# A change to a kernel

A Trainium2 kernel in raw Bass. Each change is traced through the code before it is run; then its result is given, and at the end why.

## The inputs

From the reference program:

~~~python
kernel_name = 'mk_flamingo_gated_d1_seqx_r8_b4b61e'
~~~

The reference program's inputs, by name, type and shape:

~~~text
x: float32 [16, 128, 128]
ctx_2048: float32 [16, 128, 256]
mask_BxS2_fk1: float32 [16, 128]
g_xattn: float32 [1]
g_ffn: float32 [1]
L0_xattn_W_src: float32 [256, 256]
L0_xattn_b_src: float32 [256]
L0_xattn_W_tgt: float32 [128, 128]
L0_xattn_b_tgt: float32 [128]
L0_xattn_W_out: float32 [128, 256]
L0_xattn_b_out: float32 [128]
L0_ffn_w1: float32 [8, 352, 128]
L0_ffn_w2: float32 [8, 128, 352]
L0_ffn_w3: float32 [8, 352, 128]
L0_ffn_new_w1: float32 [1, 352, 128]
L0_ffn_new_w2: float32 [1, 128, 352]
L0_ffn_new_w3: float32 [1, 352, 128]
L0_ffn_gate_weight: float32 [8, 128]
L0_ffn_new_gate_weight: float32 [1, 128]
L0_ffn_gate_bias: float32 [1]
~~~

## The kernel

This version passes the check below. Parts that the changes do not touch are left out, as marked.

~~~python
from contextlib import ExitStack
import concourse.bass as bass
from concourse import mybir
ALU = mybir.AluOpType
ACT = mybir.ActivationFunctionType
AX = mybir.AxisListType
F32 = mybir.dt.float32
BF16 = mybir.dt.bfloat16
I32 = mybir.dt.int32
F32R = mybir.dt.float32r
P = 128
NB = 16
D = 128
FC = 2
H, HD = 8, 16
HP = 32
UN = 4
NG = NB // UN
GT = UN * P
NE, HID = 9, 352
CH = [0, 128, 224]
NC = len(CH)
KH_POOL, KH_DVE = 1, 2
HH, RH = H // 2, P // 2
NT = 2 * NB + NE - 1
TR = 8
PARTS = [slice(0, 4), slice(4, 8), slice(8, 12), slice(12, 14), slice(14, 16)]
RW = D + 2
C_ID, C_WEIGHT = D, D + 1
CAP = NB * P + P
EARLY = (TR, TR)
TILES = EARLY + (NT - sum(EARLY),)
PACK, SHIFT = TR // 2, NE
NOWHERE = 1 << 20
SCALE = HD ** -0.5
MASKED = -1.0e30
LN_EPS = 1e-5
TOP_EPS = 1e-20
KNEE = 8.0
FLOOR = -88.72
STRETCH = 1024.0
CONSTS = {"ident": P, "head_rows": HH, "experts": NE, "rows_below": P, "first_rows": NE, "first_ids": 2 * UN, "nowhere": 1}
ROW_CONSTS = {"first_tiles": NE, "experts_upto": NE * NE, "tiles": NT, "digits": NT}
ROUNDER = 1.5 * 2.0 ** 23
NCTX, WARM = 3, 24
def build(nc, x, ctxT, mask, maskT, g2, consts, row_consts, w_srcT, b_src, w_tgtT, b_tgt, w_outT, b_out,
          w13T, w2T, gateT, gate_b, x_rows, y_rows, out):
    with ExitStack() as ctx:
        def sb(name, shape, dt=F32):
            return ctx.enter_context(nc.sbuf_tensor(name, shape, dt))
        def ps(name, shape):
            return ctx.enter_context(nc.psum_tensor(name, shape, F32))
        def sem(name):
            return ctx.enter_context(nc.semaphore(name))
# ... lines 55 to 85 left out
        GZ = UN * NE
# ... lines 87 to 97 left out
        stage = sb("stage", [P, 2, 2, UN, RW])
        in_tiles, tile_count, tiles_of = sb("in_tiles", [1, NE]), sb("tile_count", [1, NE]), sb("tiles_of", [1, NE])
        upto, end, jump = sb("upto", [1, NE, NE]), sb("end", [1, NE]), sb("jump", [1, NE])
        reach, step_of, used = sb("reach", [1, NE + 1]), sb("step_of", [1, NE]), sb("used", [1, NE + 1])
        jumped, row_f, row_of = sb("jumped", [1, NT, NE]), sb("row_f", [1, NT]), sb("row_of", [1, NT], I32)
        passed, expert_f = sb("passed", [1, NT, NE]), sb("expert_f", [1, NT])
        digits, packed_f = sb("digits", [1, NT]), sb("packed_f", [1, NT // PACK])
        experts_packed = sb("experts_packed", [1, NT // PACK + 1], I32)
        pads = sb("pads", [P, NE, RW])
        ids_in = sb("ids_in", [P, TR], I32)
        xg, xg_high, xg_low, ids, zero = sb("xg", [P, TR, RW]), sb("xg_high", [P, 2, P], F32R), sb("xg_low", [P, 2, P], F32R), sb("ids", [P, TR], I32), sb("zero", [P, 1], I32)
        flat = [t[:].rearrange("p a h t -> p (a h t)") for t in (probs, probsT)]
        gated, hid = (flat[0][:, i * 2 * HID:(i + 1) * 2 * HID].rearrange("p (r h) -> p r h", r=2) for i in range(2))
        hidT = flat[1][:, 0:2 * NC * P].rearrange("p (r c t) -> p r c t", r=2, c=NC)
        yt = flat[1][:, 2 * NC * P:2 * NC * P + TR * D].rearrange("p (r d) -> p r d", r=TR)
        kheads = sb("kheads", [P, HH, NB * P])
        ys = kheads[:].rearrange("p h t -> p (h t)")[:, 0:2 * NB * D].rearrange("p (b c d) -> p b c d", b=NB, c=2)
        w13_high, w13_low = sb("w13_high", [P, NE, 2, HID], F32R), sb("w13_low", [P, NE, 2, HID], F32R)
        with ExitStack() as projections:
            mask_b, ctx_r, xn1, xn1T, kT = (projections.enter_context(nc.sbuf_tensor(n, shape, F32)) for n, shape in (
                ("mask_b", [P, NB * P]), ("ctx_r", [P, NCTX, FC, GT]), ("xn1", [P, 2, UN, D]), ("xn1T", [P, 2, GT]), ("kT", [P, 2, GT])))
        w2 = sb("w2", [P, NE, NC, D])
        score_ps = ps("score_ps", [P, 2, H, P])
        pt_ps = ps("pt_ps", [P, 2, UN, P])
        ps_a, ps_b = ps("ps_a", [P, GT]), ps("ps_b", [P, GT])
        bank = [score_ps[:, i // 2, UN * (i % 2):UN * (i % 2) + UN, :] for i in range(4)]
        bank += [pt_ps[:, 0, :, :], pt_ps[:, 1, :, :]]
        bank = [b.rearrange("p a t -> p (a t)") for b in bank] + [ps_a[:, :], ps_b[:, :]]
        ld_src, ld_first, ld_bias, ld_out, ld_mask, ld_gate, ld_row = (sem(n) for n in (
            "ld_src", "ld_first", "ld_bias", "ld_out", "ld_mask", "ld_gate", "ld_row"))
        ld_res = sem("ld_res")
        ones_set = sem("ones_set")
        ld_x = [sem(f"ld_x{n}") for n in range(NG)]
        ld_ctx, ld_msk = [sem(f"ld_ctx{n}") for n in range(NG)], [sem(f"ld_msk{n}") for n in range(NG)]
        ld_w2, st_pad = sem("ld_w2"), sem("st_pad")
        ld_w13 = [sem(f"ld_w13_{n}") for n in range(NE // 3)]
        st_rows = [sem(f"st_rows{n}") for n in range(UN)]
        ld_tile = [sem(f"ld_tile{n}") for n in range(TR)]
        st_last = [sem(f"st_last{n}") for n in range(UN)]
        st_y = [sem(f"st_y{n}") for n in range(TR)]
        ld_y = [sem(f"ld_y{n}") for n in range(len(PARTS))]
        x2_stored, x2_back, st_out = sem("x2_stored"), sem("x2_back"), sem("st_out")
        dve_chain, act_chain, pool_set, table_chain = sem("dve_chain"), sem("act_chain"), sem("pool_set"), sem("table_chain")
        scaled_w = sem("scaled_w")
        stats1, var1, rstd1, ln1 = sem("stats1"), sem("var1"), sem("rstd1"), sem("ln1")
        scale1 = sem("scale1")
        xn1_turned, xn1_copied = sem("xn1_turned"), sem("xn1_copied")
        v_mm, k_mm, q_mm, r_mm = sem("v_mm"), sem("k_mm"), sem("q_mm"), sem("r_mm")
        v_done, k_done, q_done, r_done = sem("v_done"), sem("k_done"), sem("q_done"), sem("r_done")
        kh_pool, kh_dve, kh_act, res_done, bias_set = sem("kh_pool"), sem("kh_dve"), sem("kh_act"), sem("res_done"), sem("bias_set")
        v_set, scores, lessened, prob = (sem(n) for n in ("v_set", "scores", "lessened", "prob"))
        pt_a, pt_b, pt_copied, pv, o_copied = sem("pt_a"), sem("pt_b"), sem("pt_copied"), sem("pv"), sem("o_copied")
        o_turned, rdened, normed, ul_turned, ul_copied = (sem(n) for n in ("o_turned", "rdened", "normed", "ul_turned", "ul_copied"))
        o_mm, x2_done, eps_added, var2, rstd2, ln2 = (sem(n) for n in (
            "o_mm", "x2_done", "eps_added", "var2", "rstd2", "ln2"))
        lg_mm, lg_kept, lg_ready, sig_exp, route_chain = (sem(n) for n in (
            "lg_mm", "lg_kept", "lg_ready", "sig_exp", "route_chain"))
        ids_cast, ids_copied, kept, w_high, w_low = sem("ids_cast"), sem("ids_copied"), sem("kept"), sem("w_high"), sem("w_low")
        pad_set, chosen, ranked, ranks_kept, weighed, label_set, rows_known, table_set = (sem(n) for n in (
            "pad_set", "chosen", "ranked", "ranks_kept", "weighed", "label_set", "rows_known", "table_set"))
        x_turned, x_high, x_low, h1_mm, h3_mm, silu_done, hid_done = (sem(n) for n in (
            "x_turned", "x_high", "x_low", "h1_mm", "h3_mm", "silu_done", "hid_done"))
        hid_turned, hid_copied, y_mm, y_done, y_added = (sem(n) for n in ("hid_turned", "hid_copied", "y_mm", "y_done", "y_added"))
        last_copied = sem("last_copied")
        block = ctx.enter_context(nc.Block())
        def turns(step):
            for k in range(NB + 1):
                step(k, k % UN, k // UN)
        def routed(k, r, at):
            group, rest = divmod(k - at, UN)
            return group if r == at % UN and 0 <= group < NG else None
        def on(k, lag):
            return 0 <= k - lag < NB
        def after(b, n):
            return b >= n
        def tile_turns(eng, step, between):
            for k in range(sum(EARLY)):
                step(k, k % TR, k // TR)
                between(k)
            with eng.Fori(sum(EARLY) // TR, NT // TR) as i:
                for r in range(TR):
                    step(i * TR + r, r, i)
            for k in range(NT, NT + 3):
                step(k, k % TR, k // TR)
        def has(k, lag):
            return not isinstance(k, int) or 0 <= k - lag < NT
        def is_last(t):
            return isinstance(t, int) and t == NT - 1
        @block.sync
        def _(sp):
            def load_x(n):
                sp.dma_start(xs[:, n * UN:(n + 1) * UN, :], x[n * UN:(n + 1) * UN].rearrange("b t d -> t b d")).then_inc(ld_x[n], 16)
            def load_ctx(j):
                cols = slice(j * GT, (j + 1) * GT)
                sp.dma_start(ctx_r[:, j % NCTX, :, :], ctxT[:, :, cols]).then_inc(ld_ctx[j], 16)
            def load_mask(j):
                cols = slice(j * GT, (j + 1) * GT)
                sp.dma_start(mask_b[:, cols], mask[cols].partition_broadcast(P)).then_inc(ld_msk[j], 16)
            def load_w13(n):
                sp.dma_start(w13_low[:, 3 * n:3 * n + 3].bitcast(F32), w13T[3 * n:3 * n + 3].rearrange("e p a b -> p e a b")).then_inc(ld_w13[n], 16)
            load_x(0)
            load_ctx(0)
            sp.dma_start(w_src[:], w_srcT).then_inc(ld_src, 16)
            sp.dma_start(cst[:], consts).then_inc(ld_first, 16)
            sp.dma_start(w_tgt[:], w_tgtT).then_inc(ld_first, 16)
            load_mask(0)
            load_ctx(1)
            load_mask(1)
            load_x(2)
            load_ctx(2)
            load_mask(2)
            sp.dma_start(gate_w[:], gateT).then_inc(ld_gate, 16)
            sp.dma_start(gate_bb[:], gate_b.partition_broadcast(P)).then_inc(ld_gate, 16)
            load_w13(0)
            load_x(3)
            sp.wait_ge(r_mm, 2 + NG - NCTX)
            load_ctx(3)
            load_mask(3)
            load_w13(1)
            load_w13(2)
            sp.dma_start(row_cst[:], row_consts).then_inc(ld_row, 16)
            sp.wait_ge(pad_set, 2)
            sp.dma_start(x_rows[NE * CAP:NE * CAP + P], pads[:, 0, :]).then_inc(st_pad, 16)
            sp.dma_start(x_rows[0:NE * CAP].rearrange("(p n r) w -> p n (r w)", p=P, r=NE),
                         pads[:].rearrange("p r w -> p (r w)").unsqueeze(1).to_broadcast([P, CAP // P, NE * RW])).then_inc(st_pad, 16)
            sp.wait_ge(scores, 2 * UN + 1)
            sp.dma_start(w2[:], w2T.rearrange("e p a b -> p e a b")).then_inc(ld_w2, 16)
            out_tok = out.rearrange("b t d -> (b t) d").rearrange("(p n) d -> p n d", p=P)
            for n in range(len(EARLY)):
                if n == 1:
                    sp.wait_ge(x2_done, NB * 2 - 1)
                    sp.dma_start(out.rearrange("b t d -> t b d"), xs[:]).then_inc(x2_stored, 16)
                sp.wait_ge(rows_known, n + 1)
                for p in range(UN):
                    sp.wait_ge(st_rows[p], (NG - len(EARLY) + n) * 32)
                for r in range(TR):
                    if n >= 1:
                        sp.wait_ge(ids_cast, (n - 1) * TR + r + 1)
                        sp.wait_ge(y_done, (n - 1) * TR + r + 1)
                    row = sp.value_load(row_of[0:1, n * TR + r:n * TR + r + 1], min_val=0, max_val=NE * CAP)
                    sp.dma_start(xg[:, r, :], x_rows[bass.ds(row, P), :]).then_inc(ld_tile[r], 16)
            sp.wait_ge(rows_known, len(TILES))
            for p in range(UN):
                sp.wait_ge(st_last[p], 32)
            with sp.Fori(len(EARLY), NT // TR) as i:
                for r in range(TR):
                    sp.wait_ge(ids_cast, i * TR + (r + 1 - TR))
                    sp.wait_ge(y_done, i * TR + (r + 1 - TR))
                    row = sp.value_load(row_of[0:1, bass.ds(i * TR + r, 1)], min_val=0, max_val=NE * CAP)
                    sp.dma_start(xg[:, r, :], x_rows[bass.ds(row, P), :]).then_inc(ld_tile[r], 16)
            sp.wait_ge(x2_stored, 16)
            sp.wait_ge(ln2, NB)
            sp.dma_start(xs[:], out_tok).then_inc(x2_back, 16)
            for r in range(TR):
                sp.wait_ge(st_y[r], (NT // TR) * 16)
            y_tok = y_rows.rearrange("(p n c) d -> p n c d", p=P, c=2)
            sp.wait_ge(x2_back, 16)
            for g, here in enumerate(PARTS):
                sp.dma_start(ys[:, here, :, :], y_tok[:, here, :, :]).then_inc(ld_y[g], 16)
            for g, here in enumerate(PARTS):
                sp.wait_ge(y_added, 2 * g + 2)
                sp.dma_start(out_tok[:, here, :], xs[:, here, :]).then_inc(st_out, 16)
            sp.wait_ge(st_out, 16 * len(PARTS))
        @block.scalar
        def _(act):
            act.dma_start(b_val[:], b_src[D:2 * D].partition_broadcast(P)).then_inc(ld_bias, 16)
            act.dma_start(gates[:], g2.partition_broadcast(P)).then_inc(ld_out, 16)
            act.dma_start(w_out[:], w_outT).then_inc(ld_out, 16)
            act.dma_start(b_key[:], b_src[0:D].rearrange("(p o) -> p o", o=1)).then_inc(ld_bias, 16)
            act.dma_start(b_qry[:], b_tgt.rearrange("(p o) -> p o", o=1)).then_inc(ld_bias, 16)
            act.dma_start(xs[:, UN:2 * UN, :], x[UN:2 * UN].rearrange("b t d -> t b d")).then_inc(ld_x[1], 16)
            act.dma_start(b_res[:], b_out.partition_broadcast(P)).then_inc(ld_res, 16)
            act.dma_start(mask_t[:], maskT).then_inc(ld_mask, 16)
            def norm(j):
                act.wait_ge(rstd1, j + 1)
                if j >= 2:
                    act.wait_ge(xn1_turned, j - 1)
                for b in range(UN):
                    at = j * UN + b
                    last = nc.scalar.activation(xn1[:, j % 2, b, :], xs[:, at, :], ACT.Identity, scale=rs1[:, at:at + 1], bias=off1[:, at:at + 1])
                last.then_inc(ln1, 1)
            def high(e):
                act.wait_ge(ld_w13[e // 3], 16)
                nc.scalar.copy(w13_high[:, e], w13_low[:, e].bitcast(F32)).then_inc(w_high, 1)
            norm(0)
            def scale_out():
                act.wait_ge(ld_out, 2 * 16)
                nc.scalar.activation(tgates[:], gates[:], ACT.Tanh).then_inc(act_chain, 1)
                act.wait_ge(act_chain, 1)
                nc.scalar.activation(w_outg[:], w_out[:], ACT.Copy, scale=tgates[:, 0:1]).then_inc(scaled_w, 1)
            def scale_bias():
                act.wait_ge(ld_res, 16)
                nc.scalar.activation(b_resg[:], b_res[:], ACT.Copy, scale=tgates[:, 0:1]).then_inc(scaled_w, 1)
# ... lines 291 to 308 left out
            def exps(k, r, half):
                act.wait_ge(lessened, 2 * k + half + 1)
                if after(k, 2):
                    act.wait_ge(pt_b, k - 1)
                for h in range(half * UN, (half + 1) * UN):
                    last = nc.scalar.activation(probs[:, r % 2, h, :], score_ps[:, r % 2, h, :], ACT.Exp,
                                                bias=less[:, r % 2, h:h + 1])
                last.then_inc(prob, 1)
# ... lines 317 to 341 left out
            def sigmoid_exps(g):
                act.wait_ge(lg_ready, g + 1)
                if g >= 1:
                    act.wait_ge(weighed, g)
                nc.scalar.activation(sigs[:], logits[:], ACT.Exp, scale=-1.0).then_inc(sig_exp, 1)
            def turned_back(k):
                act.wait_ge(ul_turned, k - 1)
                if k >= 4:
                    act.wait_ge(o_mm, min(k - 3, NB))
                low, high = 0 if on(k, 2) else 1, 2 if on(k, 3) else 1
                nc.scalar.copy(ulT[:, k % 2, low:high, :], ps_b[:, low * P:high * P].rearrange("p (a t) -> p a t", a=high - low)).then_inc(ul_copied, 1)
            turns(step)
            nc.scalar.preload_act_table(ACT.Silu)
            def tile(k, r, i):
                if has(k, 0):
                    act.wait_ge(x_turned, k + 1)
                    if not isinstance(k, int) or k >= 2:
                        act.wait_ge(h3_mm, k - 1)
                    nc.scalar.copy(xg_high[:, r % 2, :], bank[6][:, 0:P]).then_inc(x_high, 1)
                if has(k, 1):
                    t, q = k - 1, (r - 1) % 2
                    act.wait_ge(h1_mm, t + 1)
                    if not isinstance(t, int) or t >= 2:
                        act.wait_ge(hid_done, t - 1)
                    nc.scalar.activation(gated[:, q, :], bank[q][:, 0:HID], ACT.Silu).then_inc(silu_done, 1)
                if has(k, 3):
                    t, place = k - 3, (r - 3) % TR
                    turn = i if r >= 3 else i - 1
                    act.wait_ge(y_mm, t + 1)
                    if not isinstance(k, int) or t >= TR:
                        act.wait_ge(st_y[place], turn * 16)
                    nc.scalar.activation(yt[:, place, :], bank[1 if is_last(t) else 5][:, 0:D], ACT.Copy, scale=xg[:, place, C_WEIGHT:C_WEIGHT + 1]).then_inc(y_done, 1)
                if has(k, 2) and not is_last(k - 2):
                    t, q = k - 2, r % 2
                    act.wait_ge(hid_turned, t + 1)
                    if not isinstance(t, int) or t >= 2:
                        act.wait_ge(y_mm, t - 1)
                    nc.scalar.copy(hidT[:, q, :, :], bank[4][:, 0:NC * P].rearrange("p (c t) -> p c t", c=NC)).then_inc(hid_copied, 1)
            def between(k):
                if k == 0:
                    turned_back(NB + 1)
                if k == 2:
                    turned_back(NB + 2)
                if k == 3:
                    sigmoid_exps(NG - 1)
                    nc.scalar.preload_act_table(ACT.Silu)
            tile_turns(act, tile, between)
        @block.gpsimd
        def _(pool):
# ... lines 391 to 396 left out
            nc.gpsimd.memset(pads[:], 0.0).then_inc(pad_set, 1)
            pool.wait_ge(pad_set, 1)
            nc.gpsimd.memset(v_cur[:], 0.0).then_inc(pool_set, 1)
            pool.wait_ge(pool_set, 1)
            def rstd(j):
                here = slice(j * UN, (j + 1) * UN)
                pool.wait_ge(var1, j + 1)
                nc.gpsimd.tensor_tensor(rs1[:, here], ve1[:, here], minus_half[:], ALU.pow).then_inc(scale1, 1)
                nc.gpsimd.tensor_tensor(less1[:, here], mv1[:, here, 0], minus_one[:], ALU.mult).then_inc(scale1, 1)
                pool.wait_ge(scale1, 2 * j + 2)
                nc.gpsimd.tensor_tensor(off1[:, here], less1[:, here], rs1[:, here], ALU.mult).then_inc(rstd1, 1)
            rstd(0)
            pool.wait_ge(ld_first, 2 * 16)
            nc.gpsimd.tensor_copy(pads[:, :, C_ID], part["nowhere"].to_broadcast([P, NE])).then_inc(pad_set, 1)
            rstd(1)
            pool.wait_ge(scaled_w, 2)
            for j in range(NG):
                pool.wait_ge(k_done, j + 2)
                for h in range(KH_POOL):
                    last = nc.gpsimd.tensor_tensor(kheads[:, h, j * GT:(j + 1) * GT], kT[:, j % 2, :],
                                                   head_rows[:, h:h + 1].to_broadcast([P, GT]), ALU.mult)
                last.then_inc(kh_pool, 1)
                if j + 2 < NG:
                    rstd(j + 2)
                pool.wait_ge(r_done, j + 2)
                here = xs[:, j * UN:(j + 1) * UN, :]
                nc.gpsimd.tensor_tensor(here, here, b_resg[:].unsqueeze(1).to_broadcast([P, UN, D]), ALU.add).then_inc(res_done, 1)
            def step(k, r, i):
                group, place = divmod(k - 2 * UN - 1, UN)
                if on(k, 3):
                    rstd2_of(k - 3)
                if group >= 0:
                    scatter(group, place, 0)
                if on(k, 3):
                    keep(k - 3)
                if on(k, 0):
                    if after(k, UN):
                        pool.wait_ge(pv, k - UN + 1)
                    nc.gpsimd.tensor_tensor(v_cur[:, r, :, 0:HD + 1], vals[:, k, :, :], factors[:, k:k + 1, :].to_broadcast([P, H, HD + 1]), ALU.mult).then_inc(v_set, 1)
                if group >= 0:
                    scatter(group, place, 1)
            def keep(b):
                par, place = b // UN % 2, b % UN
                pool.wait_ge(ln2, b + 1)
                nc.gpsimd.tensor_copy(stage[:, par, 1, place, 0:D], stage[:, par, 0, place, 0:D]).then_inc(kept, 1)
            def rstd2_of(b):
                q = b % 2
                pool.wait_ge(var2, b + 1)
                nc.gpsimd.tensor_scalar(ve2[:, q:q + 1], mv2[:, q, 1:2], LN_EPS, None, ALU.add).then_inc(eps_added, 1)
                pool.wait_ge(eps_added, b + 1)
                nc.gpsimd.tensor_tensor(rs2[:, q:q + 1], ve2[:, q:q + 1], minus_half[:, 0:1], ALU.pow).then_inc(rstd2, 1)
            def scatter(g, p, c):
                par = g % 2
                pool.wait_ge(label_set, g + 1)
                if g == 0 and p == 0:
                    pool.wait_ge(st_pad, 2 * 16)
                pool.wait_ge(kept, g * UN + p + 1)
                pool.indirect_dma_start(x_rows[:, :], bass.IndirectOffsetOnAxis(ap=slot[:, par, c, p:p + 1], axis=0), stage[:, par, c, p, :], None,
                                        bounds_check=last_slot, oob_is_err=False).then_inc(st_rows[p] if g < NG - 1 else st_last[p], 16)
            pool.wait_ge(v_done, NG + 1)
            pool.wait_ge(q_done, NG + 1)
            pool.wait_ge(bias_set, 2)
            last_slot = pool.to_reg(NE * CAP - 1)
            turns(step)
            last_row = pool.to_reg(2 * NB * P - 1)
            def tile(k, r):
                for t in {NT - 2: (k, k + 1), NT - 1: ()}.get(k, (k,)):
                    at = t % TR
                    pool.wait_ge(ids_cast, t + 1)
                    nc.gpsimd.tensor_tensor(ids[:, at:at + 1], ids_in[:, at:at + 1], zero[:], ALU.add).then_inc(ids_copied, 1)
                    pool.wait_ge(ids_copied, t + 1)
                pool.wait_ge(y_done, k + 1)
                pool.indirect_dma_start(y_rows[:, :], bass.IndirectOffsetOnAxis(ap=ids[:, r:r + 1], axis=0), yt[:, r, :], None,
                                        bounds_check=last_row, oob_is_err=False).then_inc(st_y[r], 16)
            def scatter_landed(g, p):
                scatter(g, p, 0)
                pool.wait_ge(st_rows[p] if g < NG - 1 else st_last[p], g * 32 + 16 if g < NG - 1 else 16)
                scatter(g, p, 1)
                pool.wait_ge(st_rows[p] if g < NG - 1 else st_last[p], g * 32 + 32 if g < NG - 1 else 32)
            rstd2_of(NB - 2)
            scatter(NG - 2, 0, 0)
            keep(NB - 2)
            scatter(NG - 2, 0, 1)
            rstd2_of(NB - 1)
            scatter(NG - 2, 1, 0)
            keep(NB - 1)
            scatter(NG - 2, 1, 1)
            scatter_landed(NG - 2, 2)
            scatter_landed(NG - 2, 3)
            for k in range(NT):
                tile(k, k % TR)
                if k == 3:
                    for p in range(UN):
                        scatter_landed(NG - 1, p)
        @block.vector
        def _(dve):
            links = [0]
            def link(ins):
                links[0] += 1
                ins.then_inc(dve_chain, 1)
                dve.wait_ge(dve_chain, links[0])
            for s, places in ((v_done, 1), (k_done, 1), (q_done, 1), (r_done, 1), (xn1_copied, 1), (kh_pool, 2), (kh_act, 2)):
                dve.sem_inc(s, places)
            nc.vector.memset(qT[:, NB * P:(NB + 1) * P], 0.0)
            nc.vector.memset(logits[:, GZ:GZ + 1], KNEE).then_inc(r_mm, 2)
            def stats(j):
                dve.wait_ge(ld_x[j], 16)
                for b in range(j * UN, (j + 1) * UN):
                    nc.vector.bn_stats(st1[:, b, :], xs[:, b, :]).then_inc(stats1, 1)
                dve.wait_ge(stats1, (j + 1) * UN)
                for b in range(j * UN, (j + 1) * UN):
                    last = nc.vector.bn_aggr(mv1[:, b, :], st1[:, b, :])
                link(last)
                here = slice(j * UN, (j + 1) * UN)
                nc.vector.tensor_scalar(ve1[:, here], mv1[:, here, 1], LN_EPS, None, ALU.add).then_inc(var1, 1)
            def mask_bias(j):
                cols = slice(j * GT, (j + 1) * GT)
                nc.vector.tensor_scalar(bias_b[:, cols], mask_b[:, cols], 0.0, MASKED, ALU.is_equal, ALU.mult).then_inc(bias_set, 1)
            def from_consts():
                dve.wait_ge(ld_mask, 16)
                dve.wait_ge(ld_first, 2 * 16)
                nc.vector.tensor_copy(factors[:, :, 0:HD], mask_t[:].unsqueeze(2).to_broadcast([P, NB, HD]))
                nc.vector.tensor_scalar(factors[:, :, HD:HD + 1], mask_t[:].unsqueeze(2), 0.0, None, ALU.not_equal).then_inc(bias_set, 1)
                nc.vector.tensor_copy(rows_below[:], part["rows_below"])
                nc.vector.tensor_copy(placed[:, 1, UN, :], part["first_rows"])
                nc.vector.memset(reach[:], 0.0)
                nc.vector.memset(used[:], 0.0)
                nc.vector.memset(experts_packed[:, NT // PACK:], 0)
            stats(0)
            dve.wait_ge(ld_bias, 3 * 16)
            def low(e):
                dve.wait_ge(w_high, e + 1)
                nc.vector.tensor_tensor(w13_low[:, e], w13_low[:, e].bitcast(F32), w13_high[:, e].bitcast(F32), ALU.subtract).then_inc(w_low, 1)
            def spread(j):
                dve.wait_ge(k_done, j + 2)
                for h in range(KH_POOL, KH_DVE):
                    last = nc.vector.tensor_scalar(kheads[:, h, j * GT:(j + 1) * GT], kT[:, j % 2, :], head_rows[:, h:h + 1], None, ALU.mult)
                last.then_inc(kh_dve, 1)
# ... lines 535 to 562 left out
            LINKS = {"clamp": 1, "keys": 4, "choose": 3, "weigh": 4, "place": 2}
            def route_link(g, stage_name, ins):
                route_links[stage_name] = route_links.get(stage_name, 0) + 1
                before = sum(n for name, n in LINKS.items() if list(LINKS).index(name) < list(LINKS).index(stage_name))
                ins.then_inc(route_chain, 1)
                dve.wait_ge(route_chain, g * sum(LINKS.values()) + before + route_links[stage_name])
            def clamp(g):
                route_links.clear()
                dve.wait_ge(lg_kept, g + 1)
                nc.vector.tensor_scalar(logits[:, 0:GZ], z[:], FLOOR, None, ALU.max).then_inc(lg_ready, 1)
                route_link(g, "clamp", nc.vector.tensor_scalar(key[:].rearrange("p b e -> p (b e)"), z[:], FLOOR, KNEE, ALU.max, ALU.min))
                assert route_links["clamp"] == LINKS["clamp"]
            def make_keys(g):
                route_links.clear()
                dve.wait_ge(sig_exp, g + 1)
                route_link(g, "keys", nc.vector.tensor_scalar(sigs[:], sigs[:], 1.0, None, ALU.add))
                route_link(g, "keys", nc.vector.reciprocal(sigs[:], sigs[:]))
                knee = sigs[:, GZ:GZ + 1]
                route_link(g, "keys", nc.vector.tensor_scalar(over[:], sigs[:, 0:GZ], knee, knee, ALU.max, ALU.subtract))
                flat_key = key[:].rearrange("p b e -> p (b e)")
                route_link(g, "keys", nc.vector.scalar_tensor_tensor(flat_key, over[:], STRETCH, flat_key, ALU.mult, ALU.add))
                assert route_links["keys"] == LINKS["keys"]
            def choose(g):
                route_links.clear()
                for b in range(UN):
                    last = nc.vector.max(top[:, b, :], key[:, b, :])
                route_link(g, "choose", last)
                for b in range(UN):
                    last = nc.vector.max_index(top_at[:, b, :], top[:, b, :], key[:, b, :])
                route_link(g, "choose", last)
                last = nc.vector.tensor_tensor(choices[:], part["experts"].unsqueeze(1).unsqueeze(1).to_broadcast([P, 2, UN, NE]),
                                               top_at[:, :, 0:2].rearrange("p b c -> p c b").unsqueeze(3).to_broadcast([P, 2, UN, NE]), ALU.is_equal)
                route_link(g, "choose", last)
                assert route_links["choose"] == LINKS["choose"]
                if g >= 1:
                    dve.wait_ge(ranked, g)
                nc.vector.tensor_tensor(both[:], choices[:, 0, :, :], choices[:, 1, :, :], ALU.add).then_inc(chosen, 1)
            def of_choices(v):
                return v.unsqueeze(1).to_broadcast([P, 2, GZ])
            flat_choices, flat_of, flat_slots = (t[:].rearrange("p c b e -> p c (b e)") for t in (choices, chosen_of, slots_of))
            def weigh(g):
                route_links.clear()
                dve.wait_ge(chosen, g + 1)
                route_link(g, "weigh", nc.vector.tensor_tensor(flat_of, flat_choices, of_choices(sigs[:, 0:GZ]), ALU.mult))
                route_link(g, "weigh", nc.vector.tensor_reduce(sel_sig[:], chosen_of[:], AX.X, ALU.add))
                route_link(g, "weigh", nc.vector.scalar_tensor_tensor(total[:], sel_sig[:, 0, :], TOP_EPS, sel_sig[:, 1, :], ALU.add, ALU.add))
                route_link(g, "weigh", nc.vector.reciprocal(total[:], total[:]))
                for p in range(UN):
                    if g >= 2:
                        dve.wait_ge(st_rows[p], (g - 1) * 32)
                nc.vector.scalar_tensor_tensor(stage[:, g % 2, :, :, C_WEIGHT], sel_sig[:], tgates[:, 1:2], total[:].unsqueeze(1).to_broadcast([P, 2, UN]),
                                               ALU.mult, ALU.mult).then_inc(weighed, 1)
                nc.vector.tensor_scalar(stage[:, g % 2, :, :, C_ID], part["first_ids"].rearrange("p (c b) -> p c b", c=2), 2.0 * UN * P * g, None, ALU.add)
                assert route_links["weigh"] == LINKS["weigh"]
            def place_rows(g):
                route_links.clear()
                dve.wait_ge(ranks_kept, g + 1)
                ranked_row = placed[:, g % 2, 0:UN, :].rearrange("p b e -> p (b e)")
                route_link(g, "place", nc.vector.tensor_tensor(flat_slots, flat_choices, of_choices(ranked_row), ALU.mult))
                route_link(g, "place", nc.vector.tensor_reduce(slot_f[:], slots_of[:], AX.X, ALU.add))
                assert route_links["place"] == LINKS["place"]
            def label_rows(g):
                nc.vector.tensor_copy(slot[:, g % 2], slot_f[:]).then_inc(label_set, 1)
            def maxima(k, r, half):
                here = slice(half * UN, (half + 1) * UN)
                dve.wait_ge(scores, 2 * k + half + 1)
                nc.vector.tensor_reduce(less[:, r % 2, here], score_ps[:, r % 2, here, :], AX.X, ALU.max, negate=True).then_inc(lessened, 1)
            def unturn(b, q):
                dve.wait_ge(o_turned, b + 1)
                turned = ps_b[:, 0:2 * P].rearrange("p (h c) -> p h c", h=H)
                nc.vector.reciprocal(rden[:, q, :], turned[:, :, HD]).then_inc(rdened, 1)
                dve.wait_ge(rdened, b + 1)
                if b >= 2:
                    dve.wait_ge(ul_turned, b - 1)
                nc.vector.tensor_tensor(upd[:, q, :].rearrange("p (h d) -> p h d", h=H), turned[:, :, 0:HD],
                                        rden[:, q, :].unsqueeze(2).to_broadcast([P, H, HD]), ALU.mult).then_inc(normed, 1)
            def norm2(b):
                q, par, place = b % 2, b // UN % 2, b % UN
                dve.wait_ge(rstd2, b + 1)
                if b >= 2 * UN:
                    dve.wait_ge(st_rows[place], (b // UN - 1) * 32)
                nc.vector.scalar_tensor_tensor(stage[:, par, 0, place, 0:D], xs[:, b, :], mv2[:, q, 0:1], rs2[:, q:q + 1].to_broadcast([P, D]),
                                               ALU.subtract, ALU.mult).then_inc(ln2, 1)
            def logits_of(g):
                dve.wait_ge(lg_mm, g * UN + UN)
                nc.vector.tensor_tensor(z[:].rearrange("p (b e) -> p b e", b=UN), ps_b[:, 3 * P:3 * P + GZ].rearrange("p (b e) -> p b e", b=UN),
                                        gate_bb[:].unsqueeze(1).to_broadcast([P, UN, NE]), ALU.add).then_inc(lg_kept, 1)
            def keep_ranks(g):
                dve.wait_ge(ranked, g + 1)
                nc.vector.tensor_tensor(placed[:, g % 2], ps_b[:, 3 * P + GZ:3 * P + 2 * GZ + NE].rearrange("p (b e) -> p b e", e=NE),
                                        placed[:, (g + 1) % 2, UN:UN + 1, :].to_broadcast([P, UN + 1, NE]), ALU.add).then_inc(ranks_kept, 1)
            def second(b):
                q = b % 2
                if b == 0:
                    dve.wait_ge(res_done, NG)
                dve.wait_ge(o_mm, b + 1)
                nc.vector.tensor_tensor(xs[:, b, :], ps_b[:, 2 * P:3 * P], xs[:, b, :], ALU.add).then_inc(x2_done, 1)
                dve.wait_ge(x2_done, b * 2 + 1)
                nc.vector.bn_stats(st2[:, q, :], xs[:, b, :]).then_inc(x2_done, 1)
                dve.wait_ge(x2_done, b * 2 + 2)
                if b >= 2:
                    dve.wait_ge(ln2, b - 1)
                nc.vector.bn_aggr(mv2[:, q, :], st2[:, q, :]).then_inc(var2, 1)
            def step(k, r, i):
                if on(k, 0):
                    maxima(k, r, 0)
                if on(k, 2):
                    unturn(k - 2, r % 2)
                if on(k, 3):
                    norm2(k - 3)
                if on(k, 0):
                    maxima(k, r, 1)
                if 2 + k < NE:
                    low(2 + k)
                if routed(k, r, UN + 3) is not None:
                    make_keys(routed(k, r, UN + 3))
                if routed(k, r, 2 * UN) is not None:
# ... lines 680 to 699 left out
            def table_link(ins):
                table_links[0] += 1
                ins.then_inc(table_chain, 1)
                dve.wait_ge(table_chain, table_links[0])
            def table_span(n):
                return TILES[n], slice(0, TILES[n]), [1, TILES[n], NE]
            def table_counts(n):
                tiles, first, by_expert = table_span(n)
                if n == 0:
                    dve.wait_ge(ld_row, 16)
                spare = (P - 1) / 2 if n == len(EARLY) else -(P - 1) / 2
                rows = placed[0:1, (n + 1) % 2, UN, :]
                table_link(nc.vector.tensor_scalar(in_tiles[:], rows, spare, 1.0 / P, ALU.add, ALU.mult))
# ... lines 713 to 732 left out
            def table_used(n):
                tiles, first, by_expert = table_span(n)
                table_link(nc.vector.tensor_scalar(reach[:, 1:NE + 1], end[:], float(tiles), None, ALU.min))
                if n:
                    table_link(nc.vector.tensor_tensor(step_of[:], reach[:, 1:NE + 1], reach[:, 0:NE], ALU.subtract))
                    table_link(nc.vector.tensor_tensor(used[:, 0:NE], used[:, 0:NE], step_of[:], ALU.add))
                else:
                    table_link(nc.vector.tensor_tensor(used[:, 0:NE], reach[:, 1:NE + 1], reach[:, 0:NE], ALU.subtract))
            turns(step)
            unturn(NB - 1, 1)
            def cast_ids(t, place, turn):
                dve.wait_ge(ld_tile[place], turn * 16 + 16)
                if not isinstance(t, int) or t >= TR:
                    dve.wait_ge(st_y[place], turn * 16)
                nc.vector.tensor_copy(ids_in[:, place:place + 1], xg[:, place, C_ID:C_ID + 1]).then_inc(ids_cast, 1)
            def tile(k, r, i):
                if has(k, 0):
                    dve.wait_ge(x_high, k + 1)
                    if not isinstance(k, int) or k >= 2:
                        dve.wait_ge(h3_mm, k - 1)
                    nc.vector.tensor_tensor(xg_low[:, r % 2, :], bank[6][:, 0:P], xg_high[:, r % 2, :].bitcast(F32), ALU.subtract).then_inc(x_low, 1)
                if has(k, 1):
                    t, q = k - 1, (r - 1) % 2
                    dve.wait_ge(silu_done, t + 1)
                    dve.wait_ge(h3_mm, t + 1)
                    if not isinstance(t, int) or t >= 2:
                        dve.wait_ge(hid_turned, t - 1)
                    nc.vector.tensor_tensor(hid[:, q, :], gated[:, q, :], bank[2 + q][:, 0:HID], ALU.mult).then_inc(hid_done, 1)
                if has(k, 3):
                    t, place = k - 3, (r - 3) % TR
                    turn = i if r >= 3 else i - 1
                    if not isinstance(t, int) or t < NT - 2:
                        cast_ids(t, place, turn)
                if is_last(k - 1):
                    cast_ids(NT - 2, (NT - 2) % TR, (NT - 2) // TR)
                    cast_ids(NT - 1, (NT - 1) % TR, (NT - 1) // TR)
                    dve.wait_ge(hid_turned, NT)
                    dve.wait_ge(y_mm, NT - 2)
                    nc.vector.tensor_copy(hidT[:, (NT - 1) % 2, :, :], bank[0][:, 0:NC * P].rearrange("p (c t) -> p c t", c=NC)).then_inc(last_copied, 1)
# ... lines 772 to 807 left out
        def _(pe):
# ... lines 809 to 840 left out
            def score_products(k, r, pair, half):
                rows, heads = slice(half * RH, (half + 1) * RH), slice(2 * pair, 2 * pair + 2)
                nc.tensor.matmul(score_ps[:, r % 2, half * HH + 2 * pair:half * HH + 2 * pair + 2, :], qT[rows, k * P:(k + 1) * P],
                                 kheads[rows, heads, k * P:(k + 1) * P], start=(pair == 0), stop=False, tile_position=(half * RH, 0),
                                 skip_group_check=True)
            def score_bias(k, r, half):
                rows = slice(half * RH, (half + 1) * RH)
                nc.tensor.matmul(score_ps[:, r % 2, half * HH:(half + 1) * HH, :], share[rows, :],
                                 bias_b[rows, k * P:(k + 1) * P].unsqueeze(1).to_broadcast([RH, HH, P]),
                                 start=False, stop=True, tile_position=(half * RH, 0), skip_group_check=True).then_inc(scores, 1)
            def step(k, r, i):
                if k == 0:
                    pe.wait_ge(q_done, NG + 1)
                if k == 1:
                    pe.wait_ge(r_done, NG + 1)
                if isinstance(k, int) and k == UN:
                    pe.wait_ge(kh_pool, NG + 2)
                    pe.wait_ge(kh_dve, NG)
# ... lines 859 to 881 left out
                if on(k, 1):
                    b, q, place = k - 1, (r - 1) % 2, (r - 1) % UN
                    pe.wait_ge(v_set, b + 1)
                    if after(b, 1):
                        pe.wait_ge(o_copied, b)
                    for h in range(H):
                        pe.wait_ge(pt_copied, b * 2 + 1 + h // UN) if h % UN == 0 else None
                        row = HP * (h % UN)
                        last = nc.tensor.matmul(ps_a[row:row + HP, (h // UN) * P:(h // UN + 1) * P], v_cur[:, place, h, :], probsT[:, q, h, :],
                                                start=True, stop=True, tile_position=(0, row))
                    last.then_inc(pv, 1)
                if on(k, 2) or on(k, 3):
                    gate_and_out(k)
            def rank(g):
                pe.wait_ge(chosen, g + 1)
                sel, at = both[:].rearrange("p b e -> p (b e)"), 3 * P + GZ
                nc.tensor.matmul(ps_b[:, at:at + GZ], rows_below[:], sel, start=True, stop=False, skip_group_check=True)
                for n in range(1, UN):
                    nc.tensor.matmul(ps_b[:, at + n * NE:at + GZ], ones[:], sel[:, 0:(UN - n) * NE], start=False, stop=(n == UN - 1), skip_group_check=True)
                for b in range(UN):
                    last = nc.tensor.matmul(ps_b[:, at + GZ:at + GZ + NE], ones[:], both[:, b, :], start=(b == 0), stop=(b == UN - 1), skip_group_check=True)
                last.then_inc(ranked, 1)
            def keep_busy(free_bank, times):
                for n in range(times):
                    nc.tensor.matmul(bank[free_bank], ones[:], ones[:].unsqueeze(1).to_broadcast([P, UN, P]), start=True, stop=True)
            def turn_out(b):
                if b == NB - 2:
                    keep_busy(2 * (b % 2), 3)
                pe.wait_ge(o_copied, b + 1)
                if b >= 1:
                    pe.wait_ge(x2_done, (b - 1) * 2 + 1)
                for a in range(2):
                    last = nc.tensor.transpose(ps_b[:, a * P:(a + 1) * P], oT[:, b % 2, a, :], ident)
                last.then_inc(o_turned, 1)
            def turn_rows(k):
                if on(k, 2):
                    if k >= 3 * UN and k % UN == 0:
                        keep_busy(2 * ((k - 1) % 2), 8 if k < NB else 5)
                    pe.wait_ge(normed, k - 1)
                    if routed(k, k % UN, 2 * UN) is not None:
# ... lines 922 to 930 left out
            def gate_and_out(k):
                pe.wait_ge(ul_copied, k - 1)
                if on(k, 3):
                    at = 3 * P + (k - 3) % UN * NE
                    nc.tensor.matmul(ps_b[:, at:at + NE], ulT[:, k % 2, 1, :], gate_w[:], start=True, stop=True).then_inc(lg_mm, 1)
                if on(k, 2):
                    nc.tensor.matmul(ps_b[:, 2 * P:3 * P], ulT[:, k % 2, 0, :], w_outg[:, 1, :], start=True, stop=True).then_inc(o_mm, 1)
# ... lines 938 to 950 left out
            def unpack_next(i, n):
                pe.reg_load(late if n % 2 else early, experts_packed[0:1, bass.ds(i * 2 + n, 1)])
            def expert(at):
                if at not in unpacked:
                    pack = pe.snap(early if 0 <= at < PACK else late, min_val=0, max_val=SHIFT ** PACK - 1)
                    unpacked[at] = pe.snap(pack // SHIFT ** (at % PACK) % SHIFT)
                return unpacked[at]
            def hidden(dst, q, e, a):
                def of(w):
                    return w[:, bass.ds(e, 1), a, :].rearrange("p o h -> p (o h)")
                nc.tensor.matmul(dst[:, 0:HID], xg_low[:, q, :], of(w13_high), start=True, stop=False)
                nc.tensor.matmul(dst[:, 0:HID], xg_high[:, q, :], of(w13_low), start=False, stop=False)
                return nc.tensor.matmul(dst[:, 0:HID], xg_high[:, q, :], of(w13_high), start=False, stop=True)
            unpack_next(0, 0)
            def tile(k, r, i):
                if r == 0:
                    unpacked.clear()
                if has(k, 0):
                    if r % PACK == PACK - 1:
                        if isinstance(k, int) and r == TR - 1:
                            pe.wait_ge(table_set, i + 2)
                        unpack_next(i, r // PACK + 1)
                    pe.wait_ge(ld_tile[r], i * 16 + 16)
                    if not isinstance(k, int) or k >= 1:
                        pe.wait_ge(x_low, k)
                    nc.tensor.transpose(bank[6][:, 0:P], xg[:, r, 0:D], ident).then_inc(x_turned, 1)
                if has(k, 1):
                    t, q = k - 1, (r - 1) % 2
                    e = expert(r - 1)
                    pe.wait_ge(x_low, t + 1)
                    if not isinstance(t, int) or t >= 2:
                        pe.wait_ge(hid_done, t - 1)
                    hidden(bank[q], q, e, 0).then_inc(h1_mm, 1)
                    hidden(bank[2 + q], q, e, 1).then_inc(h3_mm, 1)
                if has(k, 3):
                    t3, q3 = k - 3, (r - 3) % 2
                    e3 = expert(r - 3)
                    into = bank[5]
                    if is_last(t3):
                        pe.wait_ge(last_copied, 1)
                        into = bank[1]
                    else:
                        pe.wait_ge(hid_copied, t3 + 1)
                        if not isinstance(t3, int) or t3 >= 1:
                            pe.wait_ge(y_done, t3)
                    for c in range(NC):
                        last = nc.tensor.matmul(into[:, 0:D], hidT[:, q3, c, :], w2[:, bass.ds(e3, 1), c, :].rearrange("p o d -> p (o d)"),
                                                start=(c == 0), stop=(c == NC - 1))
                    last.then_inc(y_mm, 1)
                if has(k, 2) and not is_last(k - 2):
                    t2, q2 = k - 2, r % 2
                    pe.wait_ge(hid_done, t2 + 1)
                    if not isinstance(t2, int) or t2 >= 1:
                        pe.wait_ge(hid_copied, t2)
                    for c, c0 in enumerate(CH):
                        last = nc.tensor.transpose(bank[4][:, c * P:(c + 1) * P], hid[:, q2, c0:c0 + P], ident)
                    last.then_inc(hid_turned, 1)
                if is_last(k - 1):
                    pe.wait_ge(hid_done, NT)
                    for c, c0 in enumerate(CH):
                        last = nc.tensor.transpose(bank[0][:, c * P:(c + 1) * P], hid[:, (NT - 1) % 2, c0:c0 + P], ident)
                    last.then_inc(hid_turned, 1)
# ... lines 1013 to 1027 left out
def kernel(x, ctx_2048, mask_BxS2_fk1, g_xattn, g_ffn, L0_xattn_W_src, L0_xattn_b_src, L0_xattn_W_tgt, L0_xattn_b_tgt,
# ... lines 1029 to 1033 left out
    def split(a):
        return a.reshape(-1, P, a.shape[1]).transpose(1, 0, 2)
    ew1 = np.concatenate([L0_ffn_w1, L0_ffn_new_w1], axis=0)
    ew2 = np.concatenate([L0_ffn_w2, L0_ffn_new_w2], axis=0)
# ... lines 1038 to 1041 left out
    parts = {
# ... lines 1043 to 1051 left out
        "digits": np.tile(float(SHIFT) ** np.arange(PACK), NT // PACK),
# ... lines 1053 to 1075 left out
    arrays = {"in_" + k: np.ascontiguousarray(v) for k, v in arrays.items()}
    nc = bacc.Bacc("TRN2", target_bir_lowering=False, num_devices=1)
    args = [nc.dram_tensor(k, v.shape, mybir.dt.from_np(v.dtype), kind="ExternalInput").ap() for k, v in arrays.items()]
    out = nc.dram_tensor("out_0", (NB, P, D), F32, kind="ExternalOutput").ap()
    x_rows = nc.dram_tensor("x_rows", (NE * CAP + P, RW), F32).ap()
    y_rows = nc.dram_tensor("y_rows", (2 * NB * P, D), F32).ap()
    build(nc, *args, x_rows, y_rows, out)
    r = run_bass_kernel_spmd(nc, [arrays], core_ids=[0])
    return r.results[0]["out_0"]
~~~

## The check

Each version is built for the chip and then run in the instruction-level simulator with its race detector on. The run must end, and the outputs must be finite and agree with the reference within bounds. A version can fail by a data race, a semaphore race, a deadlock, NaN or inf, wrong values, a read of memory that it has not written, or a refusal by the build. The simulator fills memory that was never written with NaN and refuses most reads of bytes that still belong to an earlier tile.

## Change 1, to the kernel above

~~~diff
--- before.py
+++ after.py
@@ -468,11 +468,14 @@
                 pool.wait_ge(y_done, k + 1)
                 pool.indirect_dma_start(y_rows[:, :], bass.IndirectOffsetOnAxis(ap=ids[:, r:r + 1], axis=0), yt[:, r, :], None,
                                         bounds_check=last_row, oob_is_err=False).then_inc(st_y[r], 16)
-            def scatter_landed(g, p):
-                scatter(g, p, 0)
-                pool.wait_ge(st_rows[p] if g < NG - 1 else st_last[p], g * 32 + 16 if g < NG - 1 else 16)
-                scatter(g, p, 1)
-                pool.wait_ge(st_rows[p] if g < NG - 1 else st_last[p], g * 32 + 32 if g < NG - 1 else 32)
+            def landed(g, p):
+                return (st_rows[p], g * 32) if g < NG - 1 else (st_last[p], 0)
+            def paced(g, p):
+                for c in range(2):
+                    if p >= 1:
+                        sem_before, had = landed(g, p - 1)
+                        pool.wait_ge(sem_before, had + 16 * (c + 1))
+                    scatter(g, p, c)
             rstd2_of(NB - 2)
             scatter(NG - 2, 0, 0)
             keep(NB - 2)
@@ -481,13 +484,13 @@
             scatter(NG - 2, 1, 0)
             keep(NB - 1)
             scatter(NG - 2, 1, 1)
-            scatter_landed(NG - 2, 2)
-            scatter_landed(NG - 2, 3)
+            paced(NG - 2, 2)
+            paced(NG - 2, 3)
             for k in range(NT):
                 tile(k, k % TR)
                 if k == 3:
                     for p in range(UN):
-                        scatter_landed(NG - 1, p)
+                        paced(NG - 1, p)
         @block.vector
         def _(dve):
             links = [0]
~~~

### Trace

1. The diff has three hunks.
 - Hunk A removes `scatter_landed(g, p)` and adds `landed(g, p)`, which returns a semaphore and a base count, and `paced(g, p)`. It touches `st_rows[p]`, `st_last[p]`, the pool queue, `stage` and `slot` as DMA sources, and `x_rows` as destination.
 - Hunk B turns `scatter_landed(NG - 2, 2)` and `(NG - 2, 3)` into `paced(...)`.
 - Hunk C, inside `if k == 3`, turns `scatter_landed(NG - 1, p)` for p = 0..3 into `paced(NG - 1, p)`.

2. Constants: NB = 16, UN = 4, NG = 4. Groups 0, 1 and 2 post on `st_rows[p]`, 32 per group; group 3 posts on `st_last[p]`, 32 in all. `landed(2, p)` gives `(st_rows[p], 64)`, and `landed(3, p)` gives `(st_last[p], 0)`. These bases match the old counts: 80 and 96 for group 2, 16 and 32 for group 3.

3. Removed waits. The old order for one (g, p) was scatter c=0, wait base+16, scatter c=1, wait base+32. At the wait for base+16 only the c=0 DMA of that group was outstanding on the semaphore. At base+32 everything issued had to be complete. Neither wait had a choice of increments.

4. New order by hand, group 3:
 - p=0: `if p >= 1` is false. `scatter(3,0,0)` posts +16 on `st_last[0]`, then `scatter(3,0,1)` posts +16 on `st_last[0]`. No landing wait stands between them.
 - p=1, c=0: `pool.wait_ge(sem_before, had + 16 * (c + 1))` is `st_last[0] >= 16`, then `scatter(3,1,0)`.
 - p=1, c=1: `st_last[0] >= 32`, then `scatter(3,1,1)`.
 - p=2: `st_last[1] >= 16`, scatter, `st_last[1] >= 32`, scatter.
 - p=3: the same on `st_last[2]`.

5. Question: which increments can meet `st_last[0] >= 16`? Two DMAs are in flight on it, each raising it by 16 through the completions of separate SDMA engines. The Trainium skill's DMA page says that engines finish independently, and that two DMAs in flight sharing one semaphore let a wait pass on a mixture of the two before the first has fully landed. Ten completions of c=0 and six of c=1 make 16. Does anything between the two scatters order them? Inside `scatter` the waits are `label_set >= g + 1` and `kept >= g * UN + p + 1`; both were already met for c=0, and neither concerns the first DMA's landing. So the wait for 16 is ambiguous.

6. Group 2, reached earlier. Before hunk B the pool issues `scatter(NG - 2, 1, 0)`, `keep(NB - 1)`, `scatter(NG - 2, 1, 1)`. Both DMAs post on `st_rows[1]`, taking it from 64 to 96. `keep(15)` waits on `ln2 >= 16`, a vector count that does not depend on the DMA. Then `paced(2, 2)` with c=0 waits `st_rows[1] >= 80`, which either DMA, or a mixture, can meet. This is the first bad wait in program order. `paced(2, 3)` repeats it with `st_rows[2] >= 80` after both scatters of p=2.

7. Might the wait at 80 be unambiguous for lack of overlap? The second scatter is already issued when the wait runs, and its increment does not depend on the wait. Sharing the pool queue does not help: the Trainium skill states that nothing orders DMAs across the 16 engines, and that only the completion count does so. The ambiguity therefore exists in the program's ordering, whatever a single schedule happens to deliver.

8. Does the code as it stood already hold such a wait, which would make the finding moot? Apart from the half counts in the old helper, the waits on `st_rows` are multiples of 32. `norm2(b)` for b = 12 + p waits `st_rows[p] >= 64`. The pool's `keep(b)` waits `ln2 >= b + 1`, and `keep(12)` and `keep(13)` run in `turns` (k = 15, 16), before `scatter(2, 0, ...)`, while `keep(14)` precedes `scatter(2, 1, 0)`. So group 1 is known to be landed before group 2 posts on the same semaphore. Likewise `norm2(8 + p)` waits for 32 at k = 11 + p, and `scatter(1, p)` comes at k = 13 + p. Multi-DMA loads such as `ld_first` are awaited at their full count of 32. The half counts in the old helper were safe through the wait in between, which is the one now removed.

9. Data consequences of an early pass: the wait only paces the next scatter, whose sources `stage[:, par, c, p]` and `slot` belong to another p. Consumers on sync wait for full values: `st_rows[p] >= 64` and then 96, and `st_last[p] >= 32` for every p, which are 32-multiples that include all DMAs posted. The gathers from `x_rows` are therefore still fully ordered, and values stay right.

10. Does the 64 wait of sync mix with group 2's posts? From step 8, 64 is reached before any group 2 post on that semaphore, so no.

11. Deadlock: each new wait targets a DMA already issued by the same queue; 80 and 96 on `st_rows[1]`, 16 and 32 on `st_last[0]` are all reachable. The last p has no wait afterwards, but sync waits for it. `paced(3, 0)` needs `label_set >= 4`, as before. No cycle appears.

12. Queue depth: at most about three scatters are outstanding in the new chain, while `step` already issues pairs without a landing wait. Operands are unchanged, and the names `landed`, `sem_before` and `had` are defined before use. No build fault is visible. Whether distinct rows are chosen by `slot` is unaffected.

13. Weighing: the data paths close at the full 32-multiple waits and nothing hangs. The fault found is the half-count wait, first `st_rows[1] >= 80` with two DMAs in flight on one semaphore, repeated on `st_rows[2]` and `st_last[0..2]`. It is present on every schedule as an unordered pair of increments. The forecast is a semaphore race report; the remaining doubt is whether the detector treats same-queue pool DMAs as completing in order.

Verdict before the run: it fails with a semaphore race (chance of passing: 15 in 100).

### Result

The version failed with a semaphore race.

~~~text
SemaphoreRace: Pool (I-1569) waits for semaphore $127 st_rows1 >= 80, which can be met by Pool (I-1561) (incremented it to 80) and also by Pool (I-1566) (incremented it to 96): on hardware the wait may pass after either.
~~~

## Trying a fix

Steps 5 and 6 found this: Pool's wait `st_rows1 >= 80` is `paced(2, 2)` at c=0, with had 64. I-1561 is `scatter(2, 1, 0)`, posting 80; I-1566 is `scatter(2, 1, 1)`, posting 96. Only the full 32 of a pair is unambiguous, on `st_last` too.

~~~diff
--- before.py
+++ after.py
@@ -472,8 +472,8 @@
                 return (st_rows[p], g * 32) if g < NG - 1 else (st_last[p], 0)
             def paced(g, p):
+                if p >= 1:
+                    sem_before, had = landed(g, p - 1)
+                    pool.wait_ge(sem_before, had + 32)
                 for c in range(2):
-                    if p >= 1:
-                        sem_before, had = landed(g, p - 1)
-                        pool.wait_ge(sem_before, had + 16 * (c + 1))
                     scatter(g, p, c)
             rstd2_of(NB - 2)
~~~

Each pacing wait now counts both scatters of the previous place: 96 on `st_rows[1]` and `st_rows[2]`, 32 on `st_last[0..2]`. No other increment reaches them, and both DMAs are issued beforehand, so neither ambiguity nor deadlock remains. Two scatters of one place still overlap, as in `step`; sync waits for the last place. The remaining risk is a second fault hidden by the first, such as an ordering that the old landing waits supplied. Chance of passing: 90 in 100.

The patched version passed the check.

The run confirms that full counts remove the report; no second fault showed. The patch cures it; the patched version was not run on a chip. It gives up one overlap: the c = 0 scatter of a place now waits for the c = 1 scatter of the place before too. The second scatter of each pair still goes out without a wait for the first. Giving each copy its own semaphore would keep both half steps, but it changes the declarations, `scatter` and every wait on these semaphores. The waits on `st_last` were not tested apart.

## Why change 1 failed

A wait fails if different increments can meet it and nothing orders them. The rule comes from the message, and the Trainium skill's DMA page supports it: two DMAs in flight on one semaphore can fill each other's count. The removed `scatter_landed` put its half-count wait before the second scatter of that p, so only one increment was open.

On a chip the wait could pass early, but it only paces the next scatter, which reads another p's bytes, and the sync queue's full counts 64, 96 and 32 still guard `x_rows`. From the code, only the checker objects; a chip was not run.

The trace in hindsight. The forecast was right. Step 6 decided it: it found `st_rows[1] >= 80` with both scatters issued, which is the wait the message names.

Step 12 is false where it says "at most about three scatters are outstanding in the new chain". Before the wait in `paced(2, 2)`, (2,0,0), (2,0,1), (2,1,0) and (2,1,1) can all be open, which makes four, and an early pass adds (2,2,0) as a fifth. The verdict did not rest on this. Step 1 is also wrong that the diff has three hunks: it prints two, and the second holds both what the step calls hunk B and what it calls hunk C; nothing later depends on the count.

The result settles the doubt in step 13: the checker does not take these Pool DMAs of one queue as completing in order. The other waits named there, on `st_rows[2]` and `st_last[0..2]`, were not reported; in the patched version each of them asks for the full count of its pair.

To carry over. When a landing wait is moved behind a later DMA that posts on the same semaphore, check whether its partial count can now be met by either DMA; a wait for a part needs its own semaphore, or every increment that it does not count must be ordered after the wait or after the increments that it counts.
